# Ordering of the tensor engine's closing node products after the edge loop in the third layer's block, with the semaphores and PSUM banks around it

A Trainium2 kernel in raw Bass, reviewed for correctness before it was run.

## The reference

~~~python
import numpy as np
import jax
import jax.numpy as jnp
def _softmax(x, axis=-1):
    return jax.nn.softmax(x, axis=axis)
def _gelu(x):
    return jax.nn.gelu(x, approximate=True)
def _silu(x):
    return jax.nn.silu(x)
def _sigmoid(x):
    return jax.nn.sigmoid(x)
def _layernorm(x, axis=-1, eps=1e-05):
    m = jnp.mean(x, axis=axis, keepdims=True)
    v = jnp.var(x, axis=axis, keepdims=True)
    return (x - m) / jnp.sqrt(v + eps)
def _scatter_add(tgt, idx, src, axis=0):
    return tgt.at[idx].add(src)
def _segment_sum(src, seg, n):
    return jax.ops.segment_sum(src, seg, n)
kernel_name = 'mk_gnn_resnorm_d4_gnn_r8_b9cd20'
def setup_inputs(seed: int=0):
    np.random.seed(seed)
    _w = jnp.asarray
    def _rec_inputs():
        import jax
        import jax.numpy as jnp
        _gk = jax.random.key(seed)
        x = -0.0001006 + 1 * jax.random.normal(jax.random.fold_in(_gk, 1), (6250, 96), jnp.float32)
        _s = jax.random.randint(jax.random.fold_in(_gk, 2), (50000,), 0, 6250, jnp.int32)
        _d = jax.random.randint(jax.random.fold_in(_gk, 3), (50000,), 0, 6250, jnp.int32)
        _loop = jnp.arange(6250, dtype=jnp.int32)
        src = jnp.concatenate([_s, _d, _loop])
        dst = jnp.concatenate([_d, _s, _loop])
        _o = jnp.argsort(dst, stable=True)
        src = src[_o]
        dst = dst[_o]
        edge_attr_4 = 0.000714719 + 1.00021 * jax.random.normal(jax.random.fold_in(_gk, 12), (106250, 4), jnp.float32)
        edge_weight = jax.random.uniform(jax.random.fold_in(_gk, 14), (106250,), jnp.float32, 0.0, 1)
        return (x, src, dst, edge_attr_4, edge_weight)
    x, src, dst, edge_attr_4, edge_weight = _rec_inputs()
    def _L0_gnn_setup():
        import jax, jax.numpy as jnp
        import numpy as np
        N_NODES = 6250
        N_EDGES = 100000
        IN_DIM = 96
        HID = 96
        def _gcn_conv(x, src, dst, norm, W, b, n_nodes):
            xw = x @ W
            msg = xw[src] * norm[:, None]
            agg = jax.ops.segment_sum(msg, dst, num_segments=n_nodes)
            return agg + b
        key = jax.random.key(seed)
        k1, k2, k3, k4 = jax.random.split(key, 4)
        x = jax.random.normal(k1, (N_NODES, IN_DIM), dtype=jnp.float32)
        edge_index = jax.random.randint(k2, (2, N_EDGES), 0, N_NODES, dtype=jnp.int64)
        s1 = 1.0 / np.sqrt(IN_DIM)
        s2 = 1.0 / np.sqrt(HID)
        W1 = jax.random.normal(k3, (IN_DIM, HID), dtype=jnp.float32) * s1
        b1 = jnp.zeros((HID,), dtype=jnp.float32)
        W2 = jax.random.normal(k4, (HID, HID), dtype=jnp.float32) * s2
        b2 = jnp.zeros((HID,), dtype=jnp.float32)
        return {'x': x, 'edge_index': edge_index, 'W1': W1, 'b1': b1, 'W2': W2, 'b2': b2}
    _L0_gnn_all = _L0_gnn_setup()
    _L0_gnn_in = {k: v for k, v in _L0_gnn_all.items() if k in ('W1', 'b1', 'W2', 'b2')}
    del _L0_gnn_all
    def _L1_gnn_setup():
        import jax, jax.numpy as jnp
        import numpy as np
        N = 6250
        E = 100000
        D = 96
        def _mean_aggr(h, src, dst, num_nodes):
            msgs = h[src]
            summed = jax.ops.segment_sum(msgs, dst, num_segments=num_nodes)
            deg = jax.ops.segment_sum(jnp.ones((src.shape[0],), h.dtype), dst, num_segments=num_nodes)
            return summed / jnp.maximum(deg, 1.0)[:, None]
        def _sage_conv(h, src, dst, Wl, bl, Wr, num_nodes):
            agg = _mean_aggr(h, src, dst, num_nodes)
            return agg @ Wl.T + bl + h @ Wr.T
        key = jax.random.key(seed)
        ks = jax.random.split(key, 8)
        s = 1.0 / np.sqrt(D)
        return {'x': jax.random.normal(ks[0], (N, D), dtype=jnp.float32), 'edge_index': jax.random.randint(ks[1], (2, E), 0, N, dtype=jnp.int64), 'Wl1': jax.random.normal(ks[2], (D, D), dtype=jnp.float32) * s, 'bl1': jnp.zeros((D,), dtype=jnp.float32), 'Wr1': jax.random.normal(ks[3], (D, D), dtype=jnp.float32) * s, 'Wl2': jax.random.normal(ks[4], (D, D), dtype=jnp.float32) * s, 'bl2': jnp.zeros((D,), dtype=jnp.float32), 'Wr2': jax.random.normal(ks[5], (D, D), dtype=jnp.float32) * s}
    _L1_gnn_all = _L1_gnn_setup()
    _L1_gnn_in = {k: v for k, v in _L1_gnn_all.items() if k in ('Wl1', 'bl1', 'Wr1', 'Wl2', 'bl2', 'Wr2')}
    del _L1_gnn_all
    def _L2_gnn_setup():
        import jax, jax.numpy as jnp
        import numpy as np
        N_NODES = 6250
        N_EDGES = 100000
        D_FEAT = 96
        D_OUT = 96
        key = jax.random.key(seed)
        ks = jax.random.split(key, 6)
        feat = jax.random.normal(ks[0], (N_NODES, D_FEAT), dtype=jnp.float32)
        affine = jax.random.uniform(ks[1], (N_EDGES,), dtype=jnp.float32)
        mlp_w = jax.random.normal(ks[2], (D_OUT, 2 * D_FEAT), dtype=jnp.float32) * (1.0 / np.sqrt(2 * D_FEAT))
        mlp_b = jax.random.normal(ks[3], (D_OUT,), dtype=jnp.float32) * 0.01
        src_idx = jax.random.randint(ks[4], (N_EDGES,), 0, N_NODES, dtype=jnp.int64)
        dst_idx = jax.random.randint(ks[5], (N_EDGES,), 0, N_NODES, dtype=jnp.int64)
        return {'feat': feat, 'affine': affine, 'mlp_w': mlp_w, 'mlp_b': mlp_b, 'src_idx': src_idx, 'dst_idx': dst_idx}
    _L2_gnn_all = _L2_gnn_setup()
    _L2_gnn_in = {k: v for k, v in _L2_gnn_all.items() if k in ('mlp_w', 'mlp_b')}
    del _L2_gnn_all
    def _L3_gnn_setup():
        import jax, jax.numpy as jnp
        import numpy as np
        EPS = 1e-05
        def _mlp(h, W, b, gamma, beta):
            h = jax.nn.relu(h @ W + b)
            mu = jnp.mean(h, axis=0)
            var = jnp.mean(jnp.square(h - mu), axis=0)
            return gamma * (h - mu) * jax.lax.rsqrt(var + EPS) + beta
        key = jax.random.key(seed)
        ks = jax.random.split(key, 10)
        N, E, C_in, C_out, E_dim = (6250, 100000, 96, 96, 4)
        x = jax.random.normal(ks[0], (N, C_in), dtype=jnp.float32)
        edge_index = jax.random.randint(ks[1], (2, E), 0, N, dtype=jnp.int64)
        edge_attr = jax.random.normal(ks[2], (E, E_dim), dtype=jnp.float32)
        s = lambda fan_in: 1.0 / np.sqrt(fan_in)
        W_node = jax.random.uniform(ks[3], (C_in, C_out), jnp.float32, -s(C_in), s(C_in))
        b_node = jnp.zeros((C_out,), jnp.float32)
        g_node = jnp.ones((C_out,), jnp.float32)
        beta_node = jnp.zeros((C_out,), jnp.float32)
        W_edge = jax.random.uniform(ks[4], (E_dim, C_out), jnp.float32, -s(E_dim), s(E_dim))
        b_edge = jnp.zeros((C_out,), jnp.float32)
        g_edge = jnp.ones((C_out,), jnp.float32)
        beta_edge = jnp.zeros((C_out,), jnp.float32)
        M_in = 2 * C_in + C_out
        W_msg = jax.random.uniform(ks[5], (M_in, C_out), jnp.float32, -s(M_in), s(M_in))
        b_msg = jnp.zeros((C_out,), jnp.float32)
        g_msg = jnp.ones((C_out,), jnp.float32)
        beta_msg = jnp.zeros((C_out,), jnp.float32)
        return dict(x=x, edge_index=edge_index, edge_attr=edge_attr, W_node=W_node, b_node=b_node, g_node=g_node, beta_node=beta_node, W_edge=W_edge, b_edge=b_edge, g_edge=g_edge, beta_edge=beta_edge, W_msg=W_msg, b_msg=b_msg, g_msg=g_msg, beta_msg=beta_msg)
    _L3_gnn_all = _L3_gnn_setup()
    _L3_gnn_in = {k: v for k, v in _L3_gnn_all.items() if k in ('W_node', 'b_node', 'g_node', 'beta_node', 'W_edge', 'b_edge', 'g_edge', 'beta_edge', 'W_msg', 'b_msg', 'g_msg', 'beta_msg')}
    del _L3_gnn_all
    return {'x': x, 'src': src, 'dst': dst, 'edge_attr_4': edge_attr_4, 'edge_weight': edge_weight, 'L0_gnn_W1': _L0_gnn_in['W1'], 'L0_gnn_b1': _L0_gnn_in['b1'], 'L0_gnn_W2': _L0_gnn_in['W2'], 'L0_gnn_b2': _L0_gnn_in['b2'], 'L1_gnn_Wl1': _L1_gnn_in['Wl1'], 'L1_gnn_bl1': _L1_gnn_in['bl1'], 'L1_gnn_Wr1': _L1_gnn_in['Wr1'], 'L1_gnn_Wl2': _L1_gnn_in['Wl2'], 'L1_gnn_bl2': _L1_gnn_in['bl2'], 'L1_gnn_Wr2': _L1_gnn_in['Wr2'], 'L2_gnn_mlp_w': _L2_gnn_in['mlp_w'], 'L2_gnn_mlp_b': _L2_gnn_in['mlp_b'], 'L3_gnn_W_node': _L3_gnn_in['W_node'], 'L3_gnn_b_node': _L3_gnn_in['b_node'], 'L3_gnn_g_node': _L3_gnn_in['g_node'], 'L3_gnn_beta_node': _L3_gnn_in['beta_node'], 'L3_gnn_W_edge': _L3_gnn_in['W_edge'], 'L3_gnn_b_edge': _L3_gnn_in['b_edge'], 'L3_gnn_g_edge': _L3_gnn_in['g_edge'], 'L3_gnn_beta_edge': _L3_gnn_in['beta_edge'], 'L3_gnn_W_msg': _L3_gnn_in['W_msg'], 'L3_gnn_b_msg': _L3_gnn_in['b_msg'], 'L3_gnn_g_msg': _L3_gnn_in['g_msg'], 'L3_gnn_beta_msg': _L3_gnn_in['beta_msg']}
def reference(x, src, dst, edge_attr_4, edge_weight, L0_gnn_W1, L0_gnn_b1, L0_gnn_W2, L0_gnn_b2, L1_gnn_Wl1, L1_gnn_bl1, L1_gnn_Wr1, L1_gnn_Wl2, L1_gnn_bl2, L1_gnn_Wr2, L2_gnn_mlp_w, L2_gnn_mlp_b, L3_gnn_W_node, L3_gnn_b_node, L3_gnn_g_node, L3_gnn_beta_node, L3_gnn_W_edge, L3_gnn_b_edge, L3_gnn_g_edge, L3_gnn_beta_edge, L3_gnn_W_msg, L3_gnn_b_msg, L3_gnn_g_msg, L3_gnn_beta_msg):
    import jax
    import jax.numpy as jnp
    def _L0_gnn_ref(x, edge_index, W1, b1, W2, b2):
        import jax, jax.numpy as jnp
        import numpy as np
        N_NODES = 6250
        N_EDGES = 100000
        IN_DIM = 96
        HID = 96
        def _gcn_conv(x, src, dst, norm, W, b, n_nodes):
            xw = x @ W
            msg = xw[src] * norm[:, None]
            agg = jax.ops.segment_sum(msg, dst, num_segments=n_nodes)
            return agg + b
        n_nodes = x.shape[0]
        loops = jnp.arange(n_nodes, dtype=edge_index.dtype)
        src = jnp.concatenate([edge_index[0], loops])
        dst = jnp.concatenate([edge_index[1], loops])
        deg = jax.ops.segment_sum(jnp.ones(dst.shape, dtype=x.dtype), dst, num_segments=n_nodes)
        dinv = jnp.where(deg > 0, jax.lax.rsqrt(deg), 0.0)
        norm = dinv[src] * dinv[dst]
        h = jax.nn.relu(_gcn_conv(x, src, dst, norm, W1, b1, n_nodes))
        h = jax.nn.relu(_gcn_conv(h, src, dst, norm, W2, b2, n_nodes))
        return h
    def _L1_gnn_ref(x, edge_index, Wl1, bl1, Wr1, Wl2, bl2, Wr2):
        import jax, jax.numpy as jnp
        import numpy as np
        N = 6250
        E = 100000
        D = 96
        def _mean_aggr(h, src, dst, num_nodes):
            msgs = h[src]
            summed = jax.ops.segment_sum(msgs, dst, num_segments=num_nodes)
            deg = jax.ops.segment_sum(jnp.ones((src.shape[0],), h.dtype), dst, num_segments=num_nodes)
            return summed / jnp.maximum(deg, 1.0)[:, None]
        def _sage_conv(h, src, dst, Wl, bl, Wr, num_nodes):
            agg = _mean_aggr(h, src, dst, num_nodes)
            return agg @ Wl.T + bl + h @ Wr.T
        src, dst = (edge_index[0], edge_index[1])
        n = x.shape[0]
        h = _sage_conv(x, src, dst, Wl1, bl1, Wr1, n)
        h = jax.nn.relu(h)
        h = _sage_conv(h, src, dst, Wl2, bl2, Wr2, n)
        return h
    def _L2_gnn_ref(feat, affine, mlp_w, mlp_b, src_idx, dst_idx):
        import jax, jax.numpy as jnp
        import numpy as np
        N_NODES = 6250
        N_EDGES = 100000
        D_FEAT = 96
        D_OUT = 96
        msgs = feat[src_idx] * affine[:, None]
        agg = jax.ops.segment_sum(msgs, dst_idx, num_segments=feat.shape[0])
        gcn_feat = jnp.concatenate([feat, agg], axis=-1)
        out = gcn_feat @ mlp_w.T + mlp_b
        return out
    def _L3_gnn_ref(x, edge_index, edge_attr, W_node, b_node, g_node, beta_node, W_edge, b_edge, g_edge, beta_edge, W_msg, b_msg, g_msg, beta_msg):
        import jax, jax.numpy as jnp
        import numpy as np
        EPS = 1e-05
        def _mlp(h, W, b, gamma, beta):
            h = jax.nn.relu(h @ W + b)
            mu = jnp.mean(h, axis=0)
            var = jnp.mean(jnp.square(h - mu), axis=0)
            return gamma * (h - mu) * jax.lax.rsqrt(var + EPS) + beta
        node_feat = _mlp(x, W_node, b_node, g_node, beta_node)
        edge_feat = _mlp(edge_attr, W_edge, b_edge, g_edge, beta_edge)
        row, col = (edge_index[0], edge_index[1])
        message = jnp.concatenate([x[row], x[col], edge_feat], axis=1)
        message = _mlp(message, W_msg, b_msg, g_msg, beta_msg)
        agg = jax.ops.segment_sum(message, col, num_segments=node_feat.shape[0])
        return agg + node_feat
    edge_index = jnp.stack([src, dst])
    x = _layernorm(x + _L0_gnn_ref(x, edge_index, L0_gnn_W1, L0_gnn_b1, L0_gnn_W2, L0_gnn_b2), axis=-1)
    x = _layernorm(x + _L1_gnn_ref(x, edge_index, L1_gnn_Wl1, L1_gnn_bl1, L1_gnn_Wr1, L1_gnn_Wl2, L1_gnn_bl2, L1_gnn_Wr2), axis=-1)
    x = _layernorm(x + _L2_gnn_ref(x, edge_weight, L2_gnn_mlp_w, L2_gnn_mlp_b, src, dst), axis=-1)
    x = _layernorm(x + _L3_gnn_ref(x, edge_index, edge_attr_4, L3_gnn_W_node, L3_gnn_b_node, L3_gnn_g_node, L3_gnn_beta_node, L3_gnn_W_edge, L3_gnn_b_edge, L3_gnn_g_edge, L3_gnn_beta_edge, L3_gnn_W_msg, L3_gnn_b_msg, L3_gnn_g_msg, L3_gnn_beta_msg), axis=-1)
    return x
_drawn_inputs = setup_inputs
def setup_inputs(seed=0):
    import zlib
    import numpy as np
    out = dict(_drawn_inputs(seed))
    spreads = {'L0_gnn_b1': (0.0, 0.1),
     'L0_gnn_b2': (0.0, 0.1),
     'L1_gnn_bl1': (0.0, 0.1),
     'L1_gnn_bl2': (0.0, 0.1),
     'L3_gnn_b_node': (0.0, 0.309),
     'L3_gnn_g_node': (1.0, 0.6),
     'L3_gnn_beta_node': (0.0, 0.632),
     'L3_gnn_b_edge': (0.0, 0.1),
     'L3_gnn_g_edge': (1.0, 0.2),
     'L3_gnn_beta_edge': (0.0, 0.271),
     'L3_gnn_b_msg': (0.0, 0.1),
     'L3_gnn_g_msg': (1.0, 0.2),
     'L3_gnn_beta_msg': (0.0, 0.1)}
    factors = {'L2_gnn_mlp_b': 31.099}
    for name, (base, spread) in spreads.items():
        noise = np.random.default_rng([zlib.crc32(name.encode()), seed]).standard_normal(out[name].shape)
        drawn = base * np.exp(spread * noise) if base else spread * noise
        out[name] = jnp.asarray(drawn.astype(out[name].dtype))
    for name, factor in factors.items():
        out[name] = (out[name] * factor).astype(out[name].dtype)
    return out
~~~

## The kernel before

This version failed with a data race:

~~~text
PsumBankConflict: PSUM bank conflict (core 0): PE WRITE(ps23) and the earlier Activation READ(ps23) both use PSUM bank 2, partitions 0-31, and nothing orders them: the earlier instruction is Activation instruction #791 and engine PE is only synchronized with Activation instructions through #790. Two engines may not access one 2048-byte PSUM bank within the same 32-partition quadrant at the same time, reads included and whether or not their bytes overlap (here partitions 0-95 on Activation and 0-127 on PE): the bank is one single-ported RAM per partition and the hardware does not arbitrate. On trn2 the NEFF runs to completion and NRT reports TRAINIUM_NC_ERROR_TYPE_PSUM_COLLISION (NRT_EXEC_COMPLETED_WITH_ERR, code 1004), a colliding read can return corrupted data and a colliding Activation or DVE write is mostly dropped; measured for every pairing of a PE write, an Activation read or write and a DVE read or write in one block, clean across quadrants and across banks. Order the two with a semaphore wait, or put them on different banks. (neuron-cc's scheduler fences such pairs, in a pass concourse does not run; Tile serializes the accesses to each PSUM bank.)
[cut]
~~~

Parts that the change does not touch are left out, as marked.

~~~python
import concourse.bass as bass
from concourse import mybir
from contextlib import ExitStack
def build(nc, x, edges, tails, mats_dram, rows_dram, bias_rows, cols, w_edge, out, N, E, F, FE):
    mats = list(mats_dram)
    fp32, bf16, fp16, i32 = mybir.dt.float32, mybir.dt.bfloat16, mybir.dt.float16, mybir.dt.int32
    ALU, ACT, AX = mybir.AluOpType, mybir.ActivationFunctionType, mybir.AxisListType
    P, U = 128, 8
    GE = P * U
    NG = -(-E // GE)
    NG += -NG % 4
    NT = NG * U
    FT, RT = E // P, E % P
    NPAD_E = NG * GE - E
    NB = -(-N // P)
    CB = 7
    assert NB % CB == 0 and F % 32 == 0 and F < P and RT
    NCH = NB // CB
    CW = CB * P
    NP = NB * P
    AW = NP + P
    MAXK = -(-N // P) + 1
    EPS = 1e-5
    FAR = 1.0e6
    MISS = 4096.0
    W, PG = 20, 6
    NPAIR = NT // 2
    NWIN = -(-NPAIR // PG)
    NBP = NB + NB % 2
    KW = NBP * W
    HKW = KW // 2
    BW = PG * W
    TB = 2 * PG
# ... lines 34 to 36 left out
    NBLK = 46
    GFIRST = NBLK * TB // U
    NGATH = NG - GFIRST
    assert NBLK * TB == GFIRST * U and NGATH > 0
    ctx = ExitStack()
    with ctx:
        def sb(name, shape, dt=fp32):
            return ctx.enter_context(nc.sbuf_tensor(name, shape, dt))
        def pb(name, shape, dt=fp32):
            return ctx.enter_context(nc.psum_tensor(name, shape, dt))
        def sem(name):
            return ctx.enter_context(nc.semaphore(name))
        table = nc.dram_tensor("table", (NP, F), fp32, kind="Internal").ap()
        qtable = nc.dram_tensor("qtable", (AW, 3 * F), bf16, kind="Internal").ap()
        degrow = nc.dram_tensor("degrow", (NB, P), fp32, kind="Internal").ap()
        UH, PARTS = U // 2, 6
        KE = PARTS * UH * FE
        ea6_dram = nc.dram_tensor("ea6_dram", (P, NG * 2 * KE), bf16, kind="Internal").ap()
        blocks_dram = nc.dram_tensor("blocks_dram", (NBLK, P, NBP * BW), bf16, kind="Internal").ap()
        parts_dram = nc.dram_tensor("parts_dram", (NP, 3 * F), bf16, kind="Internal").ap()
        idx_all = sb("idx_all", [P, NG, U], i32)
        dstrel = sb("dstrel", [P, NG, U])
        X = sb("X", [P, NB, F])
        TAB = sb("TAB", [P, NB, F])
# ... lines 61 to 64 left out
        RB = spare[:, 0:NB * F].rearrange("p (b f) -> p b f", f=F)
        ea_all = spare[:, 0:NT * FE].rearrange("p (g c) -> p g c", c=U * FE)
        M = sb("M", [F + 1, len(mats), F])
# ... lines 68 to 102 left out
        ARENA = 82272 // 4
# ... lines 104 to 117 left out
        EA_END = NG * 2 * KE * 2
# ... lines 119 to 144 left out
        R = [tail[:, t_at + i * (F + 2):t_at + (i + 1) * (F + 2)] for i in range(2)]
        t_at += 2 * (F + 2)
        PL = [tail[:, t_at + i * P:t_at + (i + 1) * P] for i in range(2)]
# ... lines 148 to 194 left out
        BIAS_ROW = {"L0W1": "L0b1", "L0W2": "L0b2"}
        QN = NPAIR // 4
        assert NPAIR % 4 == 0 and QN <= P and NG <= P
        with nc.Block() as block:
            @block.gpsimd
            def _(eng):
# ... lines 201 to 228 left out
                CU = UH * FE
# ... lines 230 to 274 left out
            def _(eng):
                N_DVE = 55
# ... lines 277 to 317 left out
                GT = GFIRST * U
# ... lines 319 to 435 left out
        ROUNDS = 5
        l_rows = [sem(f"l_rows{r}") for r in range(1, ROUNDS)]
        LAYER = {1: "L0W1", 2: "L0W2", 3: "L1Wl1T", 4: "L1Wl2T"}
        NODE_W = {3: "L1Wr1T", 4: "L1Wr2T"}
        NU = NBLK + NGATH
        order = sorted([(i + 1.0, 0, i) for i in range(NBLK)] + [((k + 1.2) * NBLK / (NGATH + 0.4), 1, k) for k in range(NGATH)])
        UNITS = [(kind == 0, i) for _, kind, i in order]
        SPOT = [[p for p, (is_block, i) in enumerate(UNITS) if is_block == want] for want in (False, True)]
# ... lines 444 to 451 left out
        STRAY, RB_FIRST, RB_STEP = 66, 8, 8
        STRAY_GATHER = sum(p <= STRAY + 1 for p in SPOT[0]) - 1
        PRE, AHEAD = 4, 4
        HOTS_AT = {}
# ... lines 456 to 462 left out
        PROW = U * 3 * F // 2
# ... lines 464 to 491 left out
        with nc.Block() as block:
# ... lines 493 to 532 left out
            def _(eng):
                S = strays(eng)
# ... lines 535 to 689 left out
            def _(eng):
                S = strays(eng)
# ... lines 692 to 881 left out
            def _(eng):
                S = strays(eng)
# ... lines 884 to 1025 left out
                            stray_products(r, n)
                        if p == STRAY + 2:
                            eng.wait_ge(l_acc, S * (r + 1) + 1)
                        if p:
                            place(n - 1)
                        if r in NODE_W:
                            c = rb_chunk(p, RB_FIRST)
                            if c is not None:
                                node_T(r, c)
                            c = rb_chunk(p, RB_FIRST + 1)
                            if c is not None:
                                node_product(r, c)
                    n = unit_at(r, NU - 1)
                    place(n)
                    eng.wait_ge(acc, n + 1)
                    eng.wait_ge(l_acc, S * (r + 1) + 1)
                    for c in range(NCH):
                        product(r, c)
        NROW = 4
        summed, acc_done = sem("summed"), sem("acc_done")
        gathered = [sem(f"gathered{i}") for i in range(NROW)]
        oh_ready, k_link = sem("oh_ready"), sem("k_link")
        eaT_ps, eaT_sb, er_ps = sem("eaT_ps"), sem("eaT_sb"), sem("er_ps")
        er_relu, er_stat, est_done = sem("er_relu"), sem("er_stat"), sem("est_done")
        nd_T, nd_xT, nd_mm, nd_evac, nd_bias = sem("nd_T"), sem("nd_xT"), sem("nd_mm"), sem("nd_evac"), sem("nd_bias")
        nd_sum, nd_read, nd_out = sem("nd_sum"), sem("nd_read"), sem("nd_out")
        nd_sq, nd_link, nd_var, nd_sd, c_link = sem("nd_sq"), sem("nd_link"), sem("nd_var"), sem("nd_sd"), sem("c_link")
        xT = work[2]
        sq3 = big3[:, 0:CB * F].rearrange("p (b f) -> p b f", f=F)
        ttr = [work[1][:, 0:CB * F].rearrange("p (b f) -> p b f", f=F), work[3][:, 0:CB * F].rearrange("p (b f) -> p b f", f=F)]
        s1r, v1r = [small[:, 0:CB], small[:, 8:8 + CB]], [small[:, 16:16 + CB], small[:, 24:24 + CB]]
        ea_ps2 = ps01[0:KE, 0, :].bitcast(bf16).rearrange("p (h e) -> p h e", h=2)
        sum_ps = [ps6[0:F, 0:P], ps7[0:F, 0:P]]
        LN_FIRST, LN_SECOND = 2, 1
        def ln_first(link, tt3, s1):
            link(nc.vector.tensor_reduce(s1, tt3, AX.X, ALU.add))
            link(nc.vector.tensor_scalar(s1, s1, -1.0 / F, None, ALU.mult))
        def stddev(eng, tt3, s1, v1, root):
            eng.wait_ge(nd_var, root + 1)
            for j in range(CB):
                last = nc.scalar.activation(sq3[:, j, :], tt3[:, j, :], ACT.Square, bias=s1[:, j:j + 1], accum_out=v1[:, j:j + 1])
            last.then_inc(nd_sq, 1)
            eng.wait_ge(nd_sq, root + 1)
            eng.sem_inc(loop_gate, 1)
            nc.scalar.activation(v1, v1, ACT.Sqrt, bias=eps_col[:, 0:1], scale=1.0 / F).then_inc(nd_sd, 1)
        def ln_second(eng, link, result, tt3, s1, v1, root):
            eng.wait_ge(nd_sd, root + 1)
            link(nc.vector.reciprocal(v1, v1))
            for j in range(CB):
                last = nc.vector.tensor_scalar(result(j), tt3[:, j, :], s1[:, j:j + 1], v1[:, j:j + 1], ALU.add, ALU.mult)
            return last
        roots = [NCH]
        with nc.Block() as block:
            @block.gpsimd
            def _(eng):
                K = passes(eng)
                with eng.Fori(0, K) as k:
                    for g in range(NG):
                        eng.wait_ge(summed, k * NG + g + 1)
                        eng.sem_inc(loop_gate, 1)
                        for u in range(U):
                            eng.indirect_dma_start(
                                out=rows[g % NROW][:, u, :], out_offset=None, in_=table[:, :],
                                in_offset=bass.IndirectOffsetOnAxis(ap=idx_all[:, g, u:u + 1], axis=0)).then_inc(gathered[g % NROW], 16)
            @block.scalar
            def _(eng):
                K = passes(eng)
                eng.sem_inc(eaT_sb, 1)
                eng.sem_inc(er_stat, 1)
                with eng.Fori(0, K) as k:
                    for g in range(NG):
                        n = k * NG + g
                        if g % 2 == 0 and g // 2 < NCH:
                            eng.wait_ge(nd_T, k * NCH + (g // 2 + 1))
                            eng.wait_ge(nd_mm, k * NCH + (g // 2 + 1))
                            eng.sem_inc(loop_gate, 1)
                            nc.scalar.activation(xT[0:F, :], ps45[0:F, 0:CB, :].rearrange("p b n -> p (b n)"), ACT.Copy).then_inc(nd_xT, 1)
                        eng.wait_ge(eaT_ps, n + 3)
                        nc.scalar.activation(eaT[g % 2][:, :, :], ea_ps2, ACT.Copy).then_inc(eaT_sb, 1)
                        eng.wait_ge(er_ps, n + 1)
                        eng.wait_ge(est_done, n + 1)
                        nc.scalar.activation(big[0:F, :], ps23[0:F, :, :].rearrange("p u e -> p (u e)"), ACT.Relu,
                                             bias=cvec("b_edge"), accum_out=erst[g % 2][:, 0:1]).then_inc(er_relu, 1)
                        eng.wait_ge(er_relu, n + 1)
                        nc.scalar.activation(big2[0:F, :], big[0:F, :], ACT.Square, accum_out=erst[g % 2][:, 1:2]).then_inc(er_stat, 1)
                for c in range(NCH):
                    stddev(eng, ttr[c % 2], s1r[c % 2], v1r[c % 2], c)
            @block.vector
            def _(eng):
                K = passes(eng)
                eng.sem_inc(acc_done, 2)
                eng.sem_inc(est_done, 2)
                link = Chain(eng, k_link, 0, 4)
                start_phase(link, aggT)
                eng.wait_ge(nd_bias, 1)
                link(nc.vector.tensor_copy(bias_bc[:, :], ps45[:, 0, 0:F]))
                link.done()
                eng.sem_inc(nd_evac, 1)
                def hots(k, g):
                    eng.wait_ge(summed, k * NG + (g + 3))
                    for u in range(U):
                        last = nc.vector.tensor_scalar(oh[g % 2][:, u, :], iotak[:, :], dstrel[:, g, u:u + 1], w_all[:, g, u:u + 1],
                                                       ALU.is_equal, ALU.mult)
                    last.then_inc(oh_ready, 1)
                def node_sums(k, c):
                    n = k * NCH + c
                    cb = slice(c * CB, (c + 1) * CB)
                    eng.wait_ge(nd_mm, n + 2)
                    link = Chain(eng, c_link, n * 2, 2)
                    link(nc.vector.tensor_tensor(RB[:, cb, :], ps45[:, 0:CB, 0:F], bias_bc[:, :].unsqueeze(1).to_broadcast([P, CB, F]), ALU.add))
                    eng.sem_inc(nd_evac, 1)
                    link(nc.vector.tensor_tensor(RB[:, cb, :], RB[:, cb, :], X[:, cb, :], ALU.add))
                    link.done()
                    eng.sem_inc(loop_gate, 1)
                def into_nodes(k, g):
                    add = accumulate(eng, aggT, g, sum_ps[g % 2])
                    eng.wait_ge(summed, k * NG + (g + 5))
                    eng.wait_ge(acc_done, k * NG + (g + 2))
                    add().then_inc(acc_done, 1)
                    eng.wait_ge(er_stat, k * NG + (g + 2))
                    eng.wait_ge(est_done, k * NG + (g + 2))
                    nc.vector.tensor_tensor(est[:, :], est[:, :], erst[g % 2][:, :], ALU.add).then_inc(est_done, 1)
                with eng.Fori(0, K) as k:
                    link = Chain(eng, k_link, k * 4 + 4, 4)
                    start_pass(link)
                    link(nc.vector.memset(est[:, :], 0.0))
                    eng.sem_inc(loop_gate, 1)
                    hots(k, 0)
                    for g in range(NG):
                        if g + 1 < NG:
                            hots(k, g + 1)
                        if g % 2 == 0 and g // 2 < NCH:
                            node_sums(k, g // 2)
                        into_nodes(k, g)
                    eng.wait_ge(acc_done, k * NG + (NG + 2))
                    eng.wait_ge(est_done, k * NG + (NG + 2))
                    end_pass(link)
                    link.done()
                def first(c):
                    link = Chain(eng, nd_link, c * 4, 3)
                    t = ttr[c % 2]
                    eng.wait_ge(nd_sum, c + 1)
                    if c > 1:
                        eng.wait_ge(nd_out, c - 1)
                    link(nc.vector.tensor_tensor(t, psA[c % 2][:, 0:CB, 0:F], RB[:, c * CB:(c + 1) * CB, :], ALU.add))
                    eng.sem_inc(nd_read, 1)
                    ln_first(link, t, s1r[c % 2])
                    eng.sem_inc(nd_var, 1)
                    link.done()
                def second(c):
                    link = Chain(eng, nd_link, c * 4 + 3, 1)
                    ln_second(eng, link, lambda j: X[:, c * CB + j, :], ttr[c % 2], s1r[c % 2], v1r[c % 2], c).then_inc(nd_out, 1)
                first(0)
                eng.sem_inc(nd_link, 1)
                for c in range(1, NCH):
                    first(c)
                    eng.sem_inc(nd_link, 1)
                    second(c - 1)
                second(NCH - 1)
            @block.tensor
            def _(eng):
                K = passes(eng)
                eng.sem_inc(summed, 4)
                eng.sem_inc(eaT_ps, 2)
                eng.sem_inc(nd_mm, 1)
                nc.tensor.matmul(ps45[:, 0, 0:F], ones_row[0:1, :], bias("L2b"), start=True, stop=True).then_inc(nd_bias, 1)
                def node_sums(k, c):
                    n = k * NCH + c
                    eng.wait_ge(nd_evac, n + 1)
                    for j in range(CB):
                        last = nc.tensor.transpose(ps45[0:F, j, :], X[:, c * CB + j, :], ident[:, :])
                    last.then_inc(nd_T, 1)
                    eng.wait_ge(nd_xT, n + 1)
                    for j in range(CB):
                        last = nc.tensor.matmul(ps45[:, j, 0:F], xT[0:F, j * P:(j + 1) * P], mat("L2WaT"), start=True, stop=True)
                    last.then_inc(nd_mm, 1)
                def edge_rows(k, g):
                    n = k * NG + g
                    eng.wait_ge(eaT_sb, n + 1)
                    nc.tensor.transpose(ea_ps2[:, 0, :], ea6[:, g, 0:KE], identb[:, :])
                    nc.tensor.transpose(ea_ps2[:, 1, :], ea6[:, g, KE:2 * KE], identb[:, :]).then_inc(eaT_ps, 1)
                    eng.wait_ge(eaT_sb, n + 2)
                    eng.wait_ge(er_stat, n + 1)
                    for u in range(U):
                        last = nc.tensor.matmul(ps23[0:F, u, :], w6[:, u % UH, :], eaT[g % 2][:, u // UH, :], start=True, stop=True)
                    last.then_inc(er_ps, 1)
                def sums(k, g):
                    eng.wait_ge(oh_ready, k * NG + g + 1)
                    eng.wait_ge(acc_done, k * NG + g + 1)
                    eng.wait_ge(gathered[g % NROW], k * (NG // NROW * 16 * U) + (g // NROW + 1) * (16 * U))
                    for u in range(U):
                        last = nc.tensor.matmul(sum_ps[g % 2], rows[g % NROW][:, u, :], oh[g % 2][:, u, :], start=(u == 0), stop=(u == U - 1))
                    last.then_inc(summed, 1)
                with eng.Fori(0, K) as k:
                    for g in range(NG):
                        if g % 2 == 0 and g // 2 < NCH:
                            node_sums(k, g // 2)
                        edge_rows(k, g)
                        sums(k, g)
                eng.wait_ge(acc_done, K * NG + 2)
                eng.sem_inc(loop_gate, 1)
                for c in range(NCH):
                    if c > 1:
                        eng.wait_ge(nd_read, c - 1)
                    for j in range(CB):
                        b = c * CB + j
                        last = nc.tensor.matmul(psA[c % 2][:, j, 0:F], aggT[:, b * P:(b + 1) * P], mat("L2WbT"), start=True, stop=True)
                    last.then_inc(nd_sum, 1)
        bn = sb("bn", [F, 24])
        bn_sd, bn_pe, bn_link = sem("bn_sd"), sem("bn_pe"), sem("bn_link")
        BN_LINKS = 9
        def bcol(i):
            return bn[:, i:i + 1]
        def batchnorm(eng, link, total, square, count, gamma, beta, at, n):
            mean, var, tmp, scale, shift = bcol(at + 2), bcol(at + 3), bcol(at + 4), bcol(at), bcol(at + 1)
            link(nc.vector.tensor_scalar(mean, total, 1.0 / count, None, ALU.mult))
            link(nc.vector.tensor_scalar(var, square, 1.0 / count, None, ALU.mult))
            link(nc.vector.tensor_tensor(tmp, mean, mean, ALU.mult))
            link(nc.vector.tensor_tensor(var, var, tmp, ALU.subtract))
            link(nc.vector.tensor_scalar(var, var, 0.0, None, ALU.max))
            eng.sem_inc(bn_var, 1)
            eng.wait_ge(bn_sd, n + 1)
            link(nc.vector.reciprocal(var, var))
            link(nc.vector.tensor_tensor(scale, var, cvec(gamma), ALU.mult))
            link(nc.vector.tensor_tensor(tmp, mean, scale, ALU.mult))
            link(nc.vector.tensor_tensor(shift, cvec(beta), tmp, ALU.subtract))
        def batch_stddev(eng, at, n):
            eng.wait_ge(bn_var, n + 1)
            nc.scalar.activation(bcol(at + 3), bcol(at + 3), ACT.Sqrt, bias=eps_col[0:F, 0:1]).then_inc(bn_sd, 1)
        bn_var = sem("bn_var")
        def edge_constants(engine, eng):
            if engine == "scalar":
                batch_stddev(eng, 0, 0)
            if engine == "tensor":
                eng.wait_ge(bn_link, BN_LINKS + 4)
                nc.tensor.matmul(ps23[0:1, 0, 0:F], bcol(1), mat("Wfeat"), start=True, stop=True).then_inc(bn_pe, 1)
            if engine == "vector":
                link = Chain(eng, bn_link, 0, EDGE_LINKS)
                link(nc.vector.tensor_scalar(bcol(6), cvec("b_edge"), 0.0, None, ALU.max))
                link(nc.vector.tensor_tensor(bcol(7), bcol(6), bcol(6), ALU.mult))
                link(nc.vector.scalar_tensor_tensor(out=est[:, 0:1], in0=bcol(6), scalar=-float(NPAD_E), in1=est[:, 0:1],
                                                    op0=ALU.mult, op1=ALU.add))
                link(nc.vector.scalar_tensor_tensor(out=est[:, 1:2], in0=bcol(7), scalar=-float(NPAD_E), in1=est[:, 1:2],
                                                    op0=ALU.mult, op1=ALU.add))
                batchnorm(eng, link, est[:, 0:1], est[:, 1:2], E, "g_edge", "beta_edge", 0, 0)
                eng.wait_ge(bn_pe, 1)
                link(nc.vector.tensor_tensor(crow[0:1, :], ps23[0:1, 0, 0:F], bias("b_msg"), ALU.add))
                link(nc.vector.tensor_scalar(mat("Wfeat"), mat("Wfeat"), bcol(0), None, ALU.mult))
                link.done()
        EDGE_LINKS = BN_LINKS + 6
        qparts = [t[:, :].bitcast(bf16)[:, 0:CB * 3 * F].rearrange("p (b t f) -> p b t f", t=3, f=F) for t in (big, big3)]
        qst3 = [t[:, :].bitcast(bf16)[:, 0:CB * 3 * F].rearrange("p (b c) -> p b c", c=3 * F) for t in (big, big3)]
        qf = rows[0][:, :, :].rearrange("p u f -> p (u f)")[:, 0:CB * F].rearrange("p (b f) -> p b f", f=F)
        qpad = rows[1][:, :, :].rearrange("p u f -> p (u f)").bitcast(bf16)[:, 0:3 * F]
        nodes = [work[0][:, 0:CB * F].rearrange("p (b f) -> p b f", f=F), work[1][:, 0:CB * F].rearrange("p (b f) -> p b f", f=F)]
        nodesT = [work[2], work[3]]
        p_in, p_T, p_xT, p_mm, p_p, p_q = sem("p_in"), sem("p_T"), sem("p_xT"), sem("p_mm"), sem("p_p"), sem("p_q")
        p_r, p_tab, p_pad, p_crow, p_link = sem("p_r"), sem("p_tab"), sem("p_pad"), sem("p_crow"), sem("p_link")
        p_split, p_qmm, p_pmm = sem("p_split"), sem("p_qmm"), sem("p_pmm")
        m_q = [sem("m_q0"), sem("m_q1")]
        with nc.Block() as block:
            @block.scalar
            def _(eng):
                edge_constants("scalar", eng)
                def load(c, r):
                    eng.wait_ge(p_T, c + 1)
                    eng.sem_inc(loop_gate, 1)
                    nc.scalar.activation(nodes[r], X[:, bass.ds(c * CB, CB), :], ACT.Copy).then_inc(p_in, 1)
                def copy_back(c, r):
                    eng.wait_ge(p_T, c + 3)
                    nc.scalar.activation(nodesT[r][0:F, :], ps01[0:F, 0:CB, :].rearrange("p b n -> p (b n)"), ACT.Copy).then_inc(p_xT, 1)
                def source_operands(c):
                    eng.wait_ge(p_pmm, c + 1)
                    eng.sem_inc(loop_gate, 1)
                    nc.scalar.activation(TAB[:, bass.ds(c * CB, CB), :], ps23[:, 0:CB, 0:F], ACT.Copy).then_inc(p_p, 1)
                def node_features(c):
                    eng.wait_ge(p_mm, c + 3)
                    eng.sem_inc(loop_gate, 1)
                    nc.scalar.activation(rT[:, bass.ds(c * CW, 4 * P)], ps6[0:F, :], ACT.Relu, bias=cvec("b_node"))
                    nc.scalar.activation(rT[:, bass.ds(c * CW + 4 * P, CW - 4 * P)], ps7[0:F, 0:CW - 4 * P], ACT.Relu,
                                         bias=cvec("b_node")).then_inc(p_r, 1)
                def step(c, r, load_next=True):
                    copy_back(c, r)
                    if load_next:
                        load(c + 1, 1 - r)
                    source_operands(c - 1)
                    node_features(c - 1)
                eng.sem_inc(p_p, 1)
                load(0, 0)
                load(1, 1)
                copy_back(0, 0)
                with eng.Fori(0, NCH // 2 - 1) as i:
                    for d in range(2):
                        step(i * 2 + (1 + d), (1 + d) % 2)
                step(NCH - 2, 1)
                step(NCH - 1, 0, load_next=False)
                source_operands(NCH - 1)
                node_features(NCH - 1)
            @block.tensor
            def _(eng):
                eng.sem_inc(p_T, 2)
                eng.sem_inc(p_mm, 2)
                edge_constants("tensor", eng)
                def transposes(c, r):
                    eng.wait_ge(p_in, c + 1)
                    eng.wait_ge(p_xT, c + 1)
                    for j in range(CB):
                        last = nc.tensor.transpose(ps01[0:F, j, :], nodes[r][:, j, :], ident[:, :])
                    last.then_inc(p_T, 1)
                def products(c, r):
                    eng.wait_ge(p_xT, c + 2)
                    eng.wait_ge(p_q, c + 1)
                    for j in range(CB):
                        last = nc.tensor.matmul(ps45[:, j, 0:F], nodesT[r][0:F, j * P:(j + 1) * P], mat("Wdst"), start=True, stop=True)
                    last.then_inc(p_qmm, 1)
                    eng.wait_ge(p_p, c + 1)
                    for j in range(CB):
                        last = nc.tensor.matmul(ps23[:, j, 0:F], nodesT[r][0:F, j * P:(j + 1) * P], mat("Wsrc"), start=True, stop=True)
                    last.then_inc(p_pmm, 1)
                    eng.wait_ge(p_r, c + 1)
                    nc.tensor.matmul(ps6[0:F, :], mat("Wnode"), nodesT[r][0:F, 0:4 * P], start=True, stop=True)
                    nc.tensor.matmul(ps7[0:F, 0:CW - 4 * P], mat("Wnode"), nodesT[r][0:F, 4 * P:CW], start=True, stop=True).then_inc(p_mm, 1)
                eng.wait_ge(bn_link, EDGE_LINKS)
                nc.tensor.matmul(ps45[:, 0, 0:F], ones_row[0:1, :], crow[0:1, :], start=True, stop=True).then_inc(p_crow, 1)
                eng.sem_inc(p_xT, 1)
                eng.sem_inc(p_r, 1)
                transposes(0, 0)
                with eng.Fori(0, NCH // 2) as i:
                    for d in range(2):
                        c, r = i * 2 + (1 + d), (1 + d) % 2
                        transposes(c, r)
                        products(c - 1, 1 - r)
                products(NCH - 1, 0)
            @block.vector
            def _(eng):
                edge_constants("vector", eng)
                nc.vector.memset(qpad, 0.0).then_inc(p_pad, 1)
                nc.vector.memset(spare[F:F + 2, :], 1.0).then_inc(p_pad, 1)
                eng.wait_ge(p_crow, 1)
                nc.vector.tensor_copy(bias_bc[:, :], ps45[:, 0, 0:F]).then_inc(p_q, 1)
                eng.wait_ge(p_q, 1)
                def chunk(c, r, stores):
                    hi, mid, lo = (qparts[r][:, :, part, :] for part in range(3))
                    link = Chain(eng, p_link, c * 4, 4)
                    eng.wait_ge(p_qmm, c + 1)
                    link(nc.vector.tensor_tensor(qf, ps45[:, 0:CB, 0:F], bias_bc[:, :].unsqueeze(1).to_broadcast([P, CB, F]), ALU.add))
                    eng.sem_inc(p_q, 1)
                    eng.wait_ge(m_q[r], stores * 16 + 16)
                    link(nc.vector.tensor_copy(hi, qf))
                    link(nc.vector.tensor_tensor(qf, qf, hi, ALU.subtract))
                    link(nc.vector.tensor_copy(mid, qf))
                    link.done()
                    nc.vector.tensor_tensor(lo, qf, mid, ALU.subtract).then_inc(p_split, 1)
                    eng.wait_ge(p_split, c + 1)
                chunk(0, 0, 0)
                with eng.Fori(0, NCH // 2) as i:
                    chunk(i * 2 + 1, 1, i)
                    chunk(i * 2 + 2, 0, i + 1)
            @block.sync
            def _(eng):
                eng.wait_ge(p_pad, 2)
                for r in range(2):
                    eng.dma_start(qtable[NP + r * (P // 2):NP + (r + 1) * (P // 2), :], qpad[r * (P // 2):(r + 1) * (P // 2), :]).then_inc(m_q[r], 16)
                def store(c, r):
                    eng.wait_ge(p_split, c + 1)
                    eng.dma_start(qtable[bass.ds(c * CW, CW), :].rearrange("(b p) f -> p b f", p=P), qst3[r]).then_inc(m_q[r], 16)
                    eng.wait_ge(p_p, c + 2)
                    eng.dma_start(table[bass.ds(c * CW, CW), :].rearrange("(b p) f -> p b f", p=P),
                                  TAB[:, bass.ds(c * CB, CB), :]).then_inc(p_tab, 16)
                store(0, 0)
                with eng.Fori(0, NCH // 2) as i:
                    store(i * 2 + 1, 1)
                    store(i * 2 + 2, 0)
                eng.wait_ge(p_tab, 16 * NCH)
                eng.wait_ge(m_q[0], 16 * (NCH // 2 + 1) + 16)
                eng.wait_ge(m_q[1], 16 * (NCH // 2) + 16)
        PH = 1
        v_link = sem("v_link")
        names = "oh eaT eaTs ohT ohTs er ers pre hs relu hi sq rem mid lo msq".split()
        q = {name: sem(f"q_{name}") for name in names}
        q_win = [sem("q_win0"), sem("q_win1")]
        q_pass, f_stat, f_deg = sem("q_pass"), sem("f_stat"), sem("f_deg")
        tabf = TAB[:, :, :].rearrange("p b f -> p (b f)")
        UF = U * F
        h32, hrest, hsum = tabf[:, 0:UF], tabf[:, UF:2 * UF], big3[:, 0:UF]
        sqbuf = [work[1 + r][:, 0:UF].rearrange("p (u f) -> p u f", f=F) for r in range(2)]
        hp = [[tabf[:, 2 * UF:5 * UF].bitcast(bf16)[:, (3 * r + n) * UF:(3 * r + n + 1) * UF] for n in range(3)] for r in range(2)]
        ohb = [oh[s % 2][:, :, :].rearrange("p u n -> p (u n)").bitcast(bf16)[:, (s // 2) * GE:(s // 2 + 1) * GE].rearrange("p (u n) -> p u n", n=P)
               for s in range(4)]
        ohT_sb = big2[:, :].bitcast(bf16)[:, 0:GE].rearrange("p (u e) -> p u e", e=P)
        ohT_ps = ps45[:, 0:4, :].rearrange("p b n -> p (b n)").bitcast(bf16).rearrange("p (u e) -> p u e", e=P)
        ea_ps = ps45[0:KE, 4, :].bitcast(bf16).rearrange("p (h e) -> p h e", h=2)
        with nc.Block() as block:
            @block.gpsimd
            def _(eng):
                K = passes(eng)
                with eng.Fori(0, K) as k:
                    for g in range(NG):
                        eng.wait_ge(q["hs"], k * NG + max(g - 1, 2))
                        eng.sem_inc(loop_gate, 1)
                        for u in range(U):
# ... lines 1427 to 1430 left out
            def _(eng):
                K = passes(eng)
# ... lines 1433 to 1442 left out
            def _(eng):
                K = passes(eng)
# ... lines 1445 to 1481 left out
            def _(eng):
                K = passes(eng)
# ... lines 1484 to 1557 left out
            def _(eng):
                K = passes(eng)
# ... lines 1560 to 1617 left out
        PER = FIRST + LAST
# ... lines 1619 to 1711 left out
MATS = ["L0W1", "L0W2", "L1Wl1T", "L1Wr1T", "L1Wl2T", "L1Wr2T", "L2WaT", "L2WbT", "Wnode", "Wsrc", "Wdst", "Wfeat"]
ROWS = ["L0b1", "L0b2", "L1bl1", "L1bl2", "L2b", "b_msg"]
COLS = ["b_edge", "g_edge", "beta_edge", "b_node", "g_node", "beta_node", "g_msg", "beta_msg"]
def kernel(**inputs):
# ... lines 1716 to 1719 left out
    N, F = a["x"].shape
    E, FE = a["edge_attr_4"].shape
# ... lines 1722 to 1733 left out
    def given(name, array):
        array = np.ascontiguousarray(array)
        arrays[f"in_{name}"] = array
        return nc.dram_tensor(f"in_{name}", array.shape, mybir.dt.from_np(array.dtype), kind="ExternalInput").ap()
    x = given("x", a["x"])
    P = 128
# ... lines 1740 to 1748 left out
    out = nc.dram_tensor("out_x", (N, F), mybir.dt.float32, kind="ExternalOutput").ap()
# ... lines 1750 to 1752 left out
~~~

## The change

After the edge loop of the third layer's block, the tensor engine multiplies the aggregated messages by `L2WbT` into the two `psA` buffers while ScalarE and VectorE run the layer norm chunk by chunk. The version adds a wait on `er_stat`, so that the closing products start only after ScalarE's last edge-row statistics, whose Relu reads `ps23`, are finished. The rest of the block, including the two-deep layer-norm pipeline, is kept.

~~~diff
--- before.py
+++ after.py
@@ -1222,8 +1222,9 @@
                             node_sums(k, g // 2)
                         edge_rows(k, g)
                         sums(k, g)
                 eng.wait_ge(acc_done, K * NG + 2)
+                eng.wait_ge(er_stat, K * NG + 1)
                 eng.sem_inc(loop_gate, 1)
                 for c in range(NCH):
                     if c > 1:
                         eng.wait_ge(nd_read, c - 1)
~~~

## The check

The check is the build for the chip, then a run in the instruction-level simulator with its race detector on. The run must end, and the outputs must be finite and agree with the reference within bounds. The ways it can end:

A. it passes
B. a data race: two accesses to the same memory (SBUF, PSUM or DRAM) that nothing orders, a PSUM bank conflict among them
C. a semaphore race: a wait that different increments can meet, or an increment or clear that is not ordered with a wait and can change what the wait sees
D. deadlock or hang: instructions wait on each other for ever, whether the build finds the cycle, the simulator stops, or the run times out
E. NaN or inf turns up in an output or on the way
F. wrong values: finite, but they differ from the reference by more than the check allows
G. a read of memory that was never written or still holds another tile's data, or an access out of bounds
H. the build refuses the kernel: no space, an operand or instruction that the hardware rules do not allow, or a check of the builder such as low-precision accumulation
I. the chip stops the program with an error

## The review, before the run

**The reported conflict.** With E = 106250 and 1024 edges per group, NG is 104 and NCH is 7. In the last trip PE has waited for `eaT_sb, n + 2`, the last Copy, and for `er_stat, n + 1`, the Square of the trip before. That leaves the last Relu out, which fits "#791" against "#790". `acc_done` does not cover it, because `add().then_inc(acc_done, 1)` comes before VectorE's wait on `er_stat`.

**The new wait.** `er_stat` gets 1 from ScalarE's `sem_inc` and one per Square, so its total is exactly K·NG + 1. `eng.wait_ge(er_stat, K * NG + 1)` therefore means that the last Square is done. That Square itself waited for `er_relu`, so the last read of `ps23` is ordered.

**Deadlock.** The last Relu needs `er_ps` K·NG, which PE gives inside the loop. It also needs `est_done` K·NG, which starts at 2 and needs only earlier adds. Nothing there depends on PE's tail. Safe.

**Other banks the tail may reuse.**
- `ps01`: its last ScalarE read was already waited for through `eaT_sb`.
- `ps45`: `xT` copies are covered by `nd_xT`. VectorE's reads are covered by later `acc_done` increments behind a waited chain.
- `psA` reuse: chunk c > 1 waits `nd_read, c - 1`, which is the read of chunk c − 2. Safe.

**Edge statistics.** `erst[g % 2]` is rewritten after `est_done, n + 1`, meaning the add of n − 2 is done. The add of n waits for `er_stat, n + 2`. Safe.

**Layer-norm buffers.** `ttr`, `s1r` and `v1r` alternate, and `first(c)` waits `nd_out, c - 1`, so chunk c − 2 is finished. `nd_var` and ScalarE's `nd_sq` and `nd_sd` each rise once per chunk. Safe.

**`nd_link`, the place that deserves the least trust.** `Chain` is not shown. `bn_link` shows that every link increments once: 15 links, with PE waiting at 13 and at 15. The `sem_inc(bn_var, 1)` placed straight after a link shows that the link also waits at once for base plus its index.

With that reading, the tail counts as follows:
- `first(0)`, base 0: value 3. The manual `eng.sem_inc(nd_link, 1)` makes it 4.
- `first(1)`, base 4, waits 5, 6, 7: value 7. The manual increment makes it 8.
- `second(0)` has `Chain(eng, nd_link, c * 4 + 3, 1)`, so after the reciprocal it waits for 4. The value is already 8, so the wait does not wait for anything.

The next instruction is `tensor_scalar(..., s1[:, j:j + 1], v1[:, j:j + 1], ...)`, which reads the `v1` that the reciprocal is writing. Nothing else orders the two. The Trainium skill's VectorE page says that a per-partition statistic used as the next op's scalar operand, with no semaphore between, is read stale; the engine's drain does not protect it.

The reciprocal then brings the count to 9. `first(2)` has base 8 and waits for 9 after its `tensor_tensor`, so that wait is already met too, and the reduce may read `t` early. The manual increment fills the slot that `second` should have filled, and `second` then increments again.

The earlier run stopped at PE's first write to `ps23` in the tail, before any `second` could run. It says nothing in favour of this part. The rest of the code waits for same-engine hazards throughout (`nd_sq`, `er_relu`, `p_split`), which suggests that the detector demands it.

**Next block.** `crow` is read from `ps23` before `bn_link` reaches 15, and PE waits for that count before the `Wsrc` products. `p_p`, `p_q` and `p_r` start with matching credits. Safe.

**Numerics and shapes.** The change touches neither. The `K * NG + …` form is already used for `acc_done`.

The doubt that remains is the hidden `Chain` class. If it kept its own running count, the manual increments included, the tail would be sound.

A 0.33, B 0.51, C 0.07, D 0.03, E 0.01, F 0.03, G 0.01, H 0.01, I 0.00

Forecast: B

## The result

The version failed with a data race.

~~~text
RaceCondition: Single-core race (core 0)
READ(small) without proper synchronization with prior op WRITE(small) which is DVE instruction #3214, but this READ is only synchronized with DVE instructions through #3213.
Prior Instruction I-39009 : DVE Reciprocal wait:S[nd_sd]>=1 out=[dt.float32@small_set+16:[[64, 128], [1, 7]]] in=[dt.float32@small_set+16:[[64, 128], [1, 7]]]  update:S[nd_link]++1
Current Instruction I-39011 : DVE TensorScalarPtr wait:S[nd_link]>=4 out=[dt.float32@X_set:[[4704, 128], [1, 96]]] in=[dt.float32@work_all_set+896:[[3584, 128], [1, 96]], dt.float32@small_set:[[64, 128], [1, 1]], dt.float32@small_set+16:[[64, 128], [1, 1]]] op0=AluOpType.add reverse0=False op1=AluOpType.mult reverse1=False apply_transpose=False is_tensor_scalar_addr=False is_scalar_tensor_tensor=False is_tensor_tensor_scan=False negate_second_output=False 
~~~

## The repair

A later version passed the same check. Against the failing version:

~~~diff
--- before.py
+++ after.py
@@ -1156,36 +1156,34 @@
                             hots(k, g + 1)
                         if g % 2 == 0 and g // 2 < NCH:
                             node_sums(k, g // 2)
                         into_nodes(k, g)
                     eng.wait_ge(acc_done, k * NG + (NG + 2))
                     eng.wait_ge(est_done, k * NG + (NG + 2))
                     end_pass(link)
                     link.done()
                 def first(c):
-                    link = Chain(eng, nd_link, c * 4, 3)
+                    link = Chain(eng, nd_link, max(4 * c - 1, 0), 3)
                     t = ttr[c % 2]
                     eng.wait_ge(nd_sum, c + 1)
                     if c > 1:
                         eng.wait_ge(nd_out, c - 1)
                     link(nc.vector.tensor_tensor(t, psA[c % 2][:, 0:CB, 0:F], RB[:, c * CB:(c + 1) * CB, :], ALU.add))
                     eng.sem_inc(nd_read, 1)
                     ln_first(link, t, s1r[c % 2])
                     eng.sem_inc(nd_var, 1)
                     link.done()
                 def second(c):
-                    link = Chain(eng, nd_link, c * 4 + 3, 1)
+                    link = Chain(eng, nd_link, min(4 * c + 6, 4 * NCH - 1), 1)
                     ln_second(eng, link, lambda j: X[:, c * CB + j, :], ttr[c % 2], s1r[c % 2], v1r[c % 2], c).then_inc(nd_out, 1)
                 first(0)
-                eng.sem_inc(nd_link, 1)
                 for c in range(1, NCH):
                     first(c)
-                    eng.sem_inc(nd_link, 1)
                     second(c - 1)
                 second(NCH - 1)
             @block.tensor
             def _(eng):
                 K = passes(eng)
                 eng.sem_inc(summed, 4)
                 eng.sem_inc(eaT_ps, 2)
                 eng.sem_inc(nd_mm, 1)
                 nc.tensor.matmul(ps45[:, 0, 0:F], ones_row[0:1, :], bias("L2b"), start=True, stop=True).then_inc(nd_bias, 1)
~~~

## Which parts matter

Each of these was run through the same check:

- only the part of the repair at lines 1165 to 1165 (from `link = Chain(eng, nd_link, c * 4, 3)`) of the failing version: failed with a data race ("PsumBankConflict: PSUM bank conflict (core 0): PE WRITE(ps23) and the earlier DVE READ(ps23) both use PSUM bank 2, partitions 0-31, and nothing orders them: the earlier instruction is DVE instruction #3211 and engine PE is only synchronized with DVE instructions through #3210. Two engines may not access one 2048-byte PSUM bank within the same 32-partition quadrant at the same time, reads included and whether or not their bytes overlap (here partitions 0-127 on DVE and 0-127 on PE): the bank is one single-ported RAM per partition and the hardware does not")
- only the part of the repair at lines 1176 to 1182 (from `link = Chain(eng, nd_link, c * 4 + 3, 1)`) of the failing version: deadlocked ("DeadlockException: Deadlock detected! / simulate(): machine quiescent with 53 timeline(s) still parked — deadlock: /   core 0 I-35634: parked on DeviceAcquire { device: Engine { engine: Activation, component: WAIT_STAGE }, role: OTHER, parts: DeviceParts { mask: 65535, mode: 0 } }")

## Why

The fault is in how VectorE's tail counts `nd_link`. NB = 49 and CB = 7, so NCH = 7. Each linked instruction increments `nd_link` once, and the link then waits for its base plus its position. The tool text shows this: the Reciprocal carries `update:S[nd_link]++1`, and the next instruction carries `wait:S[nd_link]>=4`, which is the base `c * 4 + 3` plus one for c = 0.

The bases are laid out chunk by chunk, but the code issues `first(1)` before `second(0)`, with a manual increment after each `first` call in between:

- `first(0)`, base 0: three increments, value 3. `eng.sem_inc(nd_link, 1)` makes it 4.
- `first(1)`, base 4: waits for 5, 6 and 7 are genuine, value 7. The manual increment makes it 8.
- `second(0)`, base 3: the reciprocal is followed by a wait for 4. The value is already 8, so that wait is met before the reciprocal finishes.

The next `tensor_scalar` takes `v1[:, j:j + 1]` as a scalar, which the reciprocal may not have finished writing. The message fits `second(0)`, j = 0: the wait `nd_sd >= 1`, the output at offset 0 of X, and scalars at `small_set` and `small_set+16`. VectorE was known complete only through #3213, which fits the last instruction of `first(1)`. The reciprocal is #3214.

Each `second` adds one increment that the next bases do not expect. `first(2)` has base 8 but starts at 9, so its first wait is also met early. The run stopped before that.

The repair drops both manual increments and numbers the links in issue order. `first` starts at 0, 3, 7, 11, … 23. `second(0)` to `second(5)` start at 6, 10, … 26, and `second(6)` at 27. The total is 28, with no slot filled by hand. The wait after `second(0)`'s reciprocal becomes 7, with the value at 6 before it, so only the reciprocal's own completion can meet it. This is a cure, since each wait now depends on the instruction it names.

The part runs show that neither half works alone.

- Only line 1165: the value is 4 after `first(0)` and its manual increment, while `first(1)` has base 3. Its first wait, for 4, is met before its `tensor_tensor` has finished. `eng.sem_inc(nd_read, 1)` then makes `nd_read` 2 early, and PE, which waits `nd_read, c - 1` at c = 3, may write the same `psA` buffer. The reported conflict between a PE write and VectorE read #3211 on `ps23` fits this: #3211 is three before the reciprocal, the place of `first(1)`'s `tensor_tensor`. It takes `psA[1]` to lie on `ps23`; that definition is left out.
- Only lines 1176 to 1182: the value is 3 after `first(0)`. `first(1)` keeps base 4, so its `tensor_tensor` raises the count to 4 and VectorE waits for 5. In code order the next increment belongs to the `tensor_reduce` behind that wait, on the same engine. VectorE therefore waits for ever. ScalarE waits for `nd_var` 2 and PE for `nd_read` 2, both given by VectorE further on.

The added `er_stat` wait has no part in this race. It stays in the version that passes, and the `ps23` conflict with the Activation read was not reported again.

The evidence does not settle the body of `Chain`, or which later chunk would have raced next in the failing version.

## On a chip

It would probably do harm: the Trainium skill's VectorE page reports that a per-partition statistic used as the very next VectorE op's scalar operand, with no semaphore between, was read stale in every trial on trn2. Here the first block's `tensor_scalar` could scale by the standard deviation instead of its reciprocal. That measurement was of a `tensor_reduce` result, not of a reciprocal, and no chip run is shown.

## The review in hindsight

The forecast was right, and the deciding step was the count: "The value is already 8, so the wait does not wait for anything." It worked out the hidden link's rule from how `bn_link` is waited on, then followed `nd_link` in issue order rather than in chunk order. The named buffer, instruction and wait value match the message.

There is a real flaw. The review called "`psA` reuse: chunk c > 1 waits `nd_read, c - 1`, which is the read of chunk c − 2. Safe." It said the same of `nd_var`. Both semaphores are raised by plain `eng.sem_inc` calls whose order rests on the link's wait just before them. By the review's own arithmetic, `first(2)`'s first wait is already met, so `nd_read` can rise before the `psA` read ends. The one-line part run failed in that way, in `first(1)`'s place. The review noted only that the reduce may read `t` early.

## What to carry to other kernels

When a software pipeline issues a later chunk's first stage before an earlier chunk's second stage, recompute every base of a shared link semaphore in issue order, and check that the value just before each linked instruction is exactly one below the wait. A manual increment that fills a skipped slot can make a later wait true in advance. A plain increment placed straight after a link, such as one that frees a PSUM buffer for another engine, is only as well ordered as that link's wait. Clearing one race in a block lets the run reach code behind it, so that code needs its own count.
